# A change to a kernel

A Trainium2 kernel in raw Bass. Each change is traced through the code before it is run; then its result is given, and at the end why.

## The inputs

The reference program's inputs, by name, type and shape:

~~~text
L0_attn_x: float32 [8, 256, 128]
L0_attn_norm_weight: float32 [128]
L0_attn_Wk: float32 [64, 128]
L0_attn_Wv: float32 [128, 128]
L0_attn_Wq: float32 [64, 128]
L0_attn_eta: float32 [64]
L0_attn_Wout: float32 [128, 128]
L0_ffn_Wqkv: float32 [6, 128, 3072]
L0_ffn_q_scale: float32 [6, 64]
L0_ffn_k_scale: float32 [6, 64]
L0_ffn_Wo: float32 [6, 1024, 128]
L0_ffn_ln_g: float32 [6, 128]
L0_ffn_ln_b: float32 [6, 128]
L0_ffn_W1: float32 [6, 128, 682]
L0_ffn_b1: float32 [6, 682]
L0_ffn_W2: float32 [6, 341, 128]
L0_ffn_b2: float32 [6, 128]
~~~

## The kernel

This version passes the check below. Parts that the changes do not touch are left out, as marked.

~~~python
from contextlib import ExitStack
import numpy as np
import concourse.bass as bass
from concourse import mybir
from concourse.alu_op_type import AluOpType as ALU
ACT = mybir.ActivationFunctionType
AX = mybir.AxisListType
F32 = mybir.dt.float32
F32R = mybir.dt.float32r
BF16 = mybir.dt.bfloat16
BATCH, SEQ, DIM = 8, 256, 128
LAYERS, HEADS, HEAD_DIM, WINDOW = 6, 16, 64, 32
INNER = HEADS * HEAD_DIM
PAIRS = HEADS // 2
UNITS = PAIRS // 2
FFN = int(DIM * 4 * 2 / 3)
CHUNKS = [(0, 128), (128, 128), (256, FFN - 256)]
TOKENS = BATCH * SEQ
WINDOWS = SEQ // WINDOW
MASKED = -1e30
NORM_FLOOR = 1e-24
LN_SHIFT = 2.0 ** 20
SMALLS = 13
EPS = 1e-5
def tables():
# ... lines 26 to 47 left out
    mask = np.tile(mask.transpose(1, 0, 2)[:, :, None, :], (1, 1, 4, 1))
# ... lines 49 to 68 left out
MEM = 64
STEPS = 16
STEPS1 = STEPS + 1
MEM_SIZE = MEM * DIM
EPS_RMS, ETA_MIN = 1e-6, 1e-6
MEM_COLS = 2 * MEM + 2 * DIM + 2
GRAM = 2 * STEPS1 + STEPS
# ... lines 76 to 82 left out
CONST_COLS = SEQUENCE0 + BATCH
class Count:
    def __init__(self, layer, stack):
        self.layer, self.stack = layer, stack
    def __call__(self, per, b, k):
        return self.layer * (per * BATCH) + (per * (BATCH * LAYERS * self.stack + b + 2) + k + 1)
    def x(self, b):
        return self.layer * BATCH + (BATCH * (LAYERS + 1) * self.stack + b + 1)
def build(nc, xT, w_qk, w_v, w_o, w_1, w_2, smalls, mem_w, consts, maskc, out, stacks=2, layers=LAYERS):
    x2 = nc.dram_tensor("x2", (DIM, TOKENS), F32, kind="Internal").ap()
    ctx = ExitStack()
    with ctx:
        def sb(name, shape, dt=F32):
            return ctx.enter_context(nc.sbuf_tensor(name, shape, dt))
        def ps(name, cols):
            return ctx.enter_context(nc.psum_tensor(name, [128, cols], F32))
        def sem(name):
            return ctx.enter_context(nc.semaphore(name))
# ... lines 101 to 122 left out
        def sb(name, shape, dt=F32):
            return ctx2.enter_context(nc.sbuf_tensor(name, shape, dt))
# ... lines 125 to 167 left out
        bank_c = ps("bank_c", 512)
        bank_r = ps("bank_r", 512)
# ... lines 170 to 173 left out
        c_full, r_full = sem("c_full"), sem("r_full")
# ... lines 175 to 184 left out
        wvl_done, sum_done = sem("wvl_done"), sem("sum_done")
# ... lines 186 to 191 left out
        xl_done = sem("xl_done")
# ... lines 193 to 195 left out
        wl_done, rots_done = sem("wl_done"), sem("rots_done")
# ... lines 197 to 203 left out
        def chunk_buffers():
            alloc = ExitStack()
            def sb(name, shape):
                return alloc.enter_context(nc.sbuf_tensor(name, shape, F32))
# ... lines 208 to 231 left out
        NCH = SEQ // STEPS
# ... lines 233 to 244 left out
        ROOTS = 2 * STEPS
        GP0 = BATCH * STEPS
        SUMS0 = GP0 + STEPS * STEPS1
        ALL_X = BATCH * (layers + 1)
        class Chunk:
            def __init__(self, it, p):
                self.it, self.p = it, p
            def __call__(self, per, k, ahead=0):
                return self.it * (2 * per) + (per * (self.p + ahead + 2) + k + 1)
# ... lines 254 to 258 left out
            def gram(done):
                sp.wait_ge(gram_done, done(1, 0))
                for b in range(BATCH):
                    sp.dma_start(g.gram_b[b:b + 1, done.p, :, :], g.gram_s[:, GRAM * b:GRAM * b + GRAM]).then_inc(gram_in, 16)
# ... lines 263 to 272 left out
        def mid_pe(pe):
# ... lines 274 to 276 left out
            for c in range(4):
                cols = slice(512 * c, 512 * c + 512)
                pe.wait_ge(mv, 8 * c + 1)
                pe.matmul(bank_c[:, :], mean_w, g.x1[:, cols], start=True, stop=True).then_inc(mp, 1)
                for k_ in (1, 4):
                    pe.wait_ge(ma, 9 * c + k_)
                    pe.matmul(bank_c[:, :], mean_w, g.msq[:, :], start=True, stop=True).then_inc(mp, 1)
                pe.wait_ge(mv, 8 * c + 4)
                pe.matmul(bank_r[0:64, :], wk_T, g.yn[:, cols], start=True, stop=True).then_inc(mp, 1)
                pe.matmul(bank_t[0:64, :], wq_T, g.yn[:, cols], start=True, stop=True).then_inc(mp, 1)
                pe.matmul(bank_m[:, :], wv_T, g.yn[:, cols], start=True, stop=True).then_inc(mp, 1)
# ... lines 288 to 306 left out
            with pe.Fori(0, NCH // 2) as it:
                for p in range(2):
# ... lines 309 to 336 left out
                    pe.matmul(bank_c[0:64, 272:272 + BATCH], g.ones8[:, :], g.diag[:, :], start=True, stop=True)
                    pe.transpose(bank_c[0:STEPS1, 256:256 + BATCH], g.cf[:, :], ident[0:BATCH, 0:BATCH]).then_inc(cf_full, 1)
                    pe.wait_ge(scaled_done2, done(1, 0))
                    pe.wait_ge(rows_done, done(2, 1))
# ... lines 341 to 346 left out
            for c in range(4):
# ... lines 348 to 354 left out
                if c:
                    pe.wait_ge(fin_dve, 2 * c)
                pe.matmul(bank_r[:, :], wout_T, g.mem_T[:, :], start=True, stop=True).then_inc(fin_pe, 1)
        def mid_act(act):
            for s, per in ((rows_done, 2), (gram_done, 1), (gp_done, 1), (root_done, ROOTS)):
                act.sem_inc(s, 2 * per)
            act.preload_act_table_set("natural_log_exp_and_others")
            for c in range(4):
                cols = slice(512 * c, 512 * c + 512)
                for r in range(2):
                    act.wait_ge(mv, 8 * c + 2 + r)
                    act.activation(g.msq[:, :], x[:, cols], ACT.Square).then_inc(ma, 1)
                    act.wait_ge(mp, 6 * c + 2 + r)
                    act.activation(g.mlog[:, :], bank_c[:, :], ACT.Ln, bias=(eps, eps_rms)[r]).then_inc(ma, 1)
                    act.wait_ge(ma, 9 * c + 3 * r + 2)
                    if r:
# ... lines 371 to 400 left out
            with act.Fori(0, NCH // 2) as it:
                for p in range(2):
                    done = Chunk(it, p)
                    act.wait_ge(gp_full, done(1, 0))
                    act.activation(g.gp_s[:, :], bank_r[0:STEPS1, 0:BATCH * STEPS], ACT.Copy).then_inc(gp_done, 1)
                    for i in range(STEPS):
                        act.wait_ge(want_root, done(ROOTS, 2 * i))
# ... lines 408 to 412 left out
            for c in range(4):
                act.wait_ge(fin_pe, 2 * c + 1)
                if c:
                    act.wait_ge(fin_pe, 2 * c)
                act.activation(g.mem_T[:, :], bank_c[:, :], ACT.Copy).then_inc(fin_act, 1)
        def mid_pool(pool):
            for s, per in ((prep_in, 3), (coef_done, 1)):
# ... lines 420 to 422 left out
            PER = 12
# ... lines 424 to 426 left out
                def step(ins):
                    ins.then_inc(coef_step, 1)
                    n[0] += 1
                    pool.wait_ge(coef_step, base + n[0])
# ... lines 431 to 463 left out
        def mid_dve(dve):
            for s, per in ((want_root, ROOTS), (yt_done, 1), (ysq_done, 2), (by_step_done, 1), (cf_done, 2), (scaled_done2, 1), (m_done, 1)):
                dve.sem_inc(s, 2 * per)
            for c in range(4):
# ... lines 468 to 473 left out
                dve.wait_ge(mv, 8 * c + 1)
                dve.tensor_tensor(x[:, cols], g.x1[:, cols], bank_c[:, :], ALU.subtract).then_inc(mv, 1)
                dve.wait_ge(ma, 9 * c + 3)
                dve.wait_ge(mv, 8 * c + 2)
# ... lines 478 to 509 left out
            def chunk(done, base):
                p, n = done.p, [0]
                def step(ins):
                    ins.then_inc(dve_step, 1)
                    n[0] += 1
                    return n[0]
                def need(k):
                    dve.wait_ge(dve_step, base + k)
                def stt(out, in0, scalar, in1, op0, op1):
                    return dve.scalar_tensor_tensor(out=out, in0=in0, scalar=scalar, in1=in1, op0=op0, op1=op1)
                dve.wait_ge(y_full, done(1, 0))
                dve.tensor_copy(g.yt[:, :, :], bank_c[:, 0:2 * STEPS * BATCH].rearrange("p (b j) -> p b j", b=BATCH)).then_inc(yt_done, 1)
                dve.wait_ge(yt_done, done(1, 0))
                dve.tensor_tensor(g.ysq[:, 0, :, :], g.yt[:, :, 0:STEPS], g.yt[:, :, 0:STEPS], ALU.mult).then_inc(ysq_done, 1)
# ... lines 524 to 598 left out
            for c in range(4):
                cols = slice(512 * c, 512 * c + 512)
                dve.wait_ge(fin_pe, 2 * c + 2)
                dve.tensor_tensor(x[:, cols], x[:, cols], bank_r[:, :], ALU.add).then_inc(fin_dve, 1)
                dve.wait_ge(fin_dve, 2 * c + 1)
                dve.tensor_tensor(x[:, cols], x[:, cols], g.x1[:, cols], ALU.add).then_inc(fin_dve, 1)
        block = ctx.enter_context(nc.Block())
        def layer_of(layer, stack):
            return layer + LAYERS * stack
        VALUE_COPIES = (8, 8, 7, 7)
        def roles(b, last):
            nxt = b + 1 if b + 1 < BATCH or not last else None
            return nxt, b >= 0 and (b < BATCH or not last), b - 1 if b >= 1 else None
        @block.sync
        def _(sp):
# ... lines 614 to 619 left out
            for stack in range(stacks):
                if stack:
                    mid_sp(sp)
                def project_weights(layer, n, c):
                    if not isinstance(n, int) or n + c:
                        sp.wait_ge(wl_done, n * UNITS + c)
                    sp.dma_start(raw[:, c % 2, :], w_qk[layer, :, c * INNER:(c + 1) * INNER]).then_inc(raw_in[c % 2], 16)
                    if c == 1:
                        if not isinstance(n, int) or n:
                            sp.wait_ge(wvl_done, n)
                        sp.dma_start(wv_next[:, :], w_v[layer]).then_inc(wv_in, 16)
                        if not isinstance(n, int) or n:
                            sp.wait_ge(rots_done, n * 4)
                        sp.dma_start(qk_scales[:, :], smalls[layer, :, 0:4]).then_inc(scales_in, 16)
                def ffn_weights(layer, done):
                    sp.wait_ge(f_full, done(7, -1, 0))
                    sp.dma_start(wo[:, :, :], w_o[layer].rearrange("(c p) n -> p c n", p=128)).then_inc(wo_in, 16)
                    sp.wait_ge(f_full, done(7, -1, 5))
                    sp.dma_start(w1[:, :], w_1[layer]).then_inc(w1_in, 16)
                    sp.wait_ge(f_full, done(7, -1, 6))
                    sp.dma_start(w2[:, 0:2, :], w_2[layer, 0:256, :].rearrange("(c p) n -> p c n", p=128)).then_inc(w2_in, 16)
                    sp.dma_start(w2[0:FFN - 256, 2, :], w_2[layer, 256:FFN, :]).then_inc(w2_in, 16)
                    sp.wait_ge(x_ready, done.x(7))
                    sp.dma_start(small[:, :], smalls[layer, :, 4:]).then_inc(small_in, 16)
# ... lines 644 to 656 left out
                def slots(layer, streams, last):
                    done = Count(layer, stack)
                    nth = layer_of(layer, stack)
                    for b in streams:
                        nxt, _, _ = roles(b, last)
                        for i in range(4):
                            if b == 1 and i == 0:
                                ffn_weights(layer, done)
                            if not last and (b, i) in NEXT_WEIGHTS:
                                project_weights(layer + 1, nth + 1, NEXT_WEIGHTS[b, i])
                            if nxt is not None:
                                place_values(nxt, i, done)
                NEXT_WEIGHTS = {(2, 0): 0, (2, 1): 1, (6, 1): 2, (6, 2): 3}
# ... lines 670 to 688 left out
        def _(pe):
# ... lines 690 to 693 left out
            pe.wait_ge(setup, 6)
            def project(done, b, u, kind, which, bank, full):
                p = b % 2
                n = 2 * u + kind
                if kind == 0:
                    if which == 0:
                        pe.wait_ge(rq_done, done(4, b, u - 1))
                    else:
                        pe.wait_ge(kn_done, done(4, b, u - 1))
                else:
                    pe.wait_ge(prod_done, done(16, b, 4 * u + which))
                    if which == 0:
                        pe.wait_ge(sq_done, done(8, b, 2 * u))
                for a in range(2):
                    at = u * INNER + ((2 * kind + which) * 2 + a) * 128
                    w = slice(at, at + 128)
                    dst = bank[:, a * SEQ:(a + 1) * SEQ]
                    pe.matmul(dst, wh[:, w], xh[:, p, :], start=True, stop=False)
                    pe.matmul(dst, wl[:, w], xh[:, p, :], start=False, stop=False)
                    last = pe.matmul(dst, wh[:, w], xl[:, p, :], start=False, stop=True)
                last.then_inc(full, 1)
            def values(done, b, m, before):
                p, (j, e) = b % 2, divmod(m, 2)
                before()
                t, w = slice(128 * j, 128 * j + 128), slice(512 * e, 512 * e + 512)
                pe.matmul(bank_m[:, :], xh[:, p, t], wvh[:, w], start=True, stop=False)
                pe.matmul(bank_m[:, :], xh[:, p, t], wvl[:, w], start=False, stop=False)
                pe.matmul(bank_m[:, :], xl[:, p, t], wvh[:, w], start=False, stop=True).then_inc(v_full, 1)
            def norms(done, b, u):
                pe.wait_ge(sq_done, done(8, b, 2 * u + 1))
                pe.wait_ge(o_done, done(4, b - 1, u - 1))
                for a in range(2):
                    for kind in range(2):
                        last = pe.matmul(bank_o[32 * kind:32 * kind + 32, SEQ:2 * SEQ], head_sum[:, a, :], sq[:, kind, a, :],
                                         start=(a == 0), stop=(a == 1))
                last.then_inc(nsum_full, 1)
            def spread_norms(done, b, u):
                pe.wait_ge(rnorml_done, done(4, b, u))
                pe.wait_ge(prod_done, done(16, b, 4 * u + 3))
                for a in range(2):
                    pe.matmul(bank_r[:, a * SEQ:(a + 1) * SEQ], spread[32:64, a, :], rnormh[32:64, :], start=True, stop=False)
                    last = pe.matmul(bank_r[:, a * SEQ:(a + 1) * SEQ], spread[32:64, a, :], rnorml[32:64, :],
                                     start=False, stop=True)
                last.then_inc(spread_full, 1)
                for j in range(2):
                    last = pe.transpose(bank_c[:, SEQ + 32 * j:SEQ + 32 * j + 32], rnorm[0:32, 128 * j:128 * j + 128],
                                        ident[0:32, 0:32])
                last.then_inc(rqt_full, 1)
            def scores(done, b, i):
                p, j, oct_ = b % 2, i // 2, i % 2
                half = 256 * (i % 2)
                pe.wait_ge(kn_done, done(4, b, 2 * oct_ + 1))
                pe.wait_ge(qadd_done, done(4, b, 2 * oct_ + 1))
                pe.wait_ge(diff_done, done(4, b, i - 2))
                for e in range(2):
                    pe.matmul(bank_s[:, 512 * e + half:512 * e + half + 256], identb[:, :], mask[:, j, :],
                              start=True, stop=False, skip_group_check=True)
                for c in range(4):
                    for g in range(4):
                        t = 128 * j + WINDOW * g
                        lo = 0 if t == 0 else WINDOW
                        n = WINDOW + lo
                        for e in range(2):
                            rows = slice(64 * e, 64 * e + 64)
                            s0 = 512 * e + half + 64 * c + WINDOW - lo
                            last = pe.matmul(bank_s[32 * g:32 * g + 32, s0:s0 + n],
                                             q[rows, p, 4 * oct_ + c, t:t + WINDOW], k[rows, p, 4 * oct_ + c, t - lo:t + WINDOW],
                                             start=False, stop=True, skip_group_check=True)
                last.then_inc(s_full, 1)
            def probs_T(done, b, i):
                pe.wait_ge(prob_done, done(4, b, i))
                pe.wait_ge(ot_done, done(4, b, i - 1))
                for c in range(4):
                    last = pe.transpose(bank_t[:, 128 * c:128 * c + 128], prob[:, i % 2, 128 * c:128 * c + 128], ident)
                last.then_inc(pt_full, 1)
# ... lines 769 to 785 left out
            def out_T(done, b, i):
                pe.wait_ge(o_done, done(4, b, i))
                pe.wait_ge(pt_done, done(4, b, i))
                for c in range(4):
                    last = pe.transpose(bank_t[:, 128 * c:128 * c + 128], o[:, i % 2, 128 * c:128 * c + 128], ident)
                last.then_inc(ot_full, 1)
            def ffn(done, b, step, before):
                before()
                if step == 0:
                    pe.wait_ge(ot_done, done(4, b, 3))
                    for c in range(PAIRS):
                        last = pe.matmul(bank_m[:, 0:SEQ], wo[:, c, :], oT[:, c, :], start=(c == 0), stop=(c == PAIRS - 1))
                elif step in (1, 2):
                    if step == 1:
                        pe.wait_ge(fs_done, done(2, b, 1))
                    else:
                        pe.wait_ge(fq_done, done(1, b, 0))
                    last = pe.matmul(bank_m[:, 0:SEQ], mean_w, (fs if step == 1 else fq)[:, :], start=True, stop=True)
                elif step < 6:
                    c0, n = CHUNKS[step - 3]
                    if step == 3:
                        pe.wait_ge(fn_done, done(1, b, 0))
                    pe.matmul(bank_m[0:n, 0:SEQ], w1[:, c0:c0 + n], fn[:, :], start=True, stop=True)
                    last = pe.matmul(bank_m[0:n, SEQ:2 * SEQ], w1[:, FFN + c0:FFN + c0 + n], fn[:, :], start=True, stop=True)
                else:
                    pe.wait_ge(hid_done, done(3, b, 2))
                    for c, (_, n) in enumerate(CHUNKS):
                        last = pe.matmul(bank_m[:, 0:SEQ], w2[0:n, c, :], hid[0:n, c, :], start=(c == 0), stop=(c == 2))
                last.then_inc(f_full, 1)
            for stack in range(stacks):
                if stack:
                    mid_pe(pe)
                for c in range(TOKENS // 512):
                    for h in range(2):
# ... lines 820 to 827 left out
                        else:
                            pe.wait_ge(pro_act, (stack * 4 + c) * 3 + 1)
                            src = sq[:, 0, :, :].rearrange("p a t -> p (a t)")
                        pe.matmul(bank_c[:, :], mean_w, src, start=True, stop=True).then_inc(pro_pe, 1)
                pe.wait_ge(pro_dve, (stack * 4 + 4) * 2)
                pe.wait_ge(setup, 6 + 3 * stack)
                def slots(layer, streams, last):
                    done = Count(layer, stack)
                    nth = layer_of(layer, stack)
                    used = {"m": None}
                    def m_free():
                        if used["m"] is None:
                            pe.wait_ge(x_ready, done.x(7))
                            if streams[0] == 1:
                                pe.wait_ge(v_done, done(4, 1, 3))
                        else:
                            pe.wait_ge(*used["m"])
                    def V(b, w):
                        values(done, b, w, m_free)
                        used["m"] = (v_done, done(4, b, w))
                    def F(b, step):
                        ffn(done, b, step, m_free)
                        used["m"] = [(x1_done, done(1, b, 0)), (fc_done, done(1, b, 0)), (fl_done, done(1, b, 0)),
                                     (hid_done, done(3, b, 0)), (hid_done, done(3, b, 1)), (hid_done, done(3, b, 2)),
                                     (x_ready, done.x(b + BATCH))][step]
                    for b in streams:
                        nxt, att, prev = roles(b, last)
                        for i in range(4):
                            if att:
                                scores(done, b, i)
                            if prev is not None and i > 0:
                                if prev == 0 and i == 2:
                                    pe.wait_ge(w1_in, nth * 16 + 16)
                                F(prev, [None, 1, 3, 5][i])
                            if nxt is not None:
                                if i == 0:
                                    pe.wait_ge(xl_done, done(1, nxt, 0))
                                if nxt % BATCH == 0:
                                    pe.wait_ge(wl_done, (nth + nxt // BATCH) * UNITS + i + 2)
                                project(done, nxt, i, 0, 0, bank_c, c_full)
                                project(done, nxt, i, 0, 1, bank_r, r_full)
                            if att and i:
                                out_T(done, b, i - 1)
                            elif i == 0 and prev is not None:
                                out_T(done, prev, 3)
                            if nxt is not None:
                                if nxt % BATCH == 0 and i == 0:
                                    pe.wait_ge(wvl_done, nth + nxt // BATCH + 1)
                                V(nxt, i)
                                project(done, nxt, i, 1, 0, bank_c, c_full)
                                project(done, nxt, i, 1, 1, bank_r, r_full)
                            if att:
                                probs_T(done, b, i)
                            if nxt is not None:
                                norms(done, nxt, i)
                            if prev is not None:
                                if prev == 0 and i == 0:
                                    pe.wait_ge(wo_in, nth * 16 + 16)
                                if prev == 0 and i == 3:
                                    pe.wait_ge(w2_in, nth * 32 + 32)
                                F(prev, [0, 2, 4, 6][i])
                            if att:
                                attend(done, b, i, nxt is not None)
                            if nxt is not None:
                                spread_norms(done, nxt, i)
                slots(0, range(-1, 1), False)
                if layers > 1:
                    with pe.Fori(0, layers - 1) as layer:
                        slots(layer, range(1, BATCH + 1), False)
                slots(layers - 1, range(1, BATCH + 1), True)
        @block.scalar
        def _(act):
            for s, per in ((sq_done, 8), (log_done, 4), (rnorm_done, 4), (v_done, 4), (prob_done, 4), (pt_done, 4),
                           (ot_done, 4), (xh_done, 1), (fq_done, 1), (fl_done, 1), (fr_done, 1), (gelu_done, 3)):
                act.sem_inc(s, 2 * per)
            act.wait_ge(const_in, 32)
            act.preload_act_table_set("natural_log_exp_and_others")
            for stack in range(stacks):
                if stack:
                    mid_act(act)
                for c in range(TOKENS // 512):
# ... lines 909 to 912 left out
                    act.wait_ge(pro_pe, at * 2 + 2)
                    act.activation(diff[:, 0, :], bank_c[:, :], ACT.Ln, bias=eps).then_inc(pro_act, 1)
                    act.wait_ge(pro_act, at * 3 + 2)
                    act.activation(diff[:, 1, :], diff[:, 0, :], ACT.Exp, scale=-0.5).then_inc(pro_act, 1)
                def slots(layer, streams, last):
                    done = Count(layer, stack)
                    nth = layer_of(layer, stack)
                    def to_xh(b):
                        act.wait_ge(xs_done, done(2, b, 1))
                        act.wait_ge(r_full, done(8, b - 2, 7))
                        act.wait_ge(v_full, done(4, b - 2, 3))
                        act.activation(xh[:, b % 2, :], xs[:, b % 2, :], ACT.Copy).then_inc(xh_done, 1)
                    def square(b, u, kind):
                        act.wait_ge(c_full, done(8, b, 2 * u + kind))
                        if kind == 0:
                            act.wait_ge(nsum_full, done(4, b, u - 1))
                        act.activation(sq[:, kind, :, :], bank_c[:, :].rearrange("p (a t) -> p a t", a=2), ACT.Square)\
                            .then_inc(sq_done, 1)
                    def values_out(b, m):
                        act.wait_ge(v_full, done(4, b, m))
                        used, of = (m - 2, b) if m >= 2 else (m + 2, b - 1)
                        act.wait_ge(v_in[used], done(16 * VALUE_COPIES[used], of, 16 * VALUE_COPIES[used] - 1))
                        act.activation(v_rows_s[:, m % 2, :], bank_m[:, :], ACT.Copy).then_inc(v_done, 1)
                    def rnorms(b, u):
                        act.wait_ge(clamp_done, done(4, b, u))
                        act.activation(nlog[:, :], nsum[:, :], ACT.Ln).then_inc(log_done, 1)
                        act.wait_ge(log_done, done(4, b, u))
                        act.wait_ge(rqt_full, done(4, b, u - 1))
                        act.activation(rnormh[:, :], nlog[:, :], ACT.Exp, bias=norm_bias, scale=-0.5)
                        act.activation(rnorm[:, :], nlog[:, :], ACT.Exp, bias=norm_bias, scale=-0.5).then_inc(rnorm_done, 1)
                    def exps(b, i):
                        act.wait_ge(scaled_done, done(4, b, i))
                        act.wait_ge(pt_full, done(4, b, i - 2))
                        act.wait_ge(sum_done, done(4, b, i - 2))
                        act.activation(prob[:, i % 2, :], diff[:, i % 2, :], ACT.Exp).then_inc(prob_done, 1)
                    def probs_out(b, i):
                        act.wait_ge(pt_full, done(4, b, i))
                        act.wait_ge(o_full, done(4, b, i - 2))
                        act.activation(probT[:, i % 2, :], bank_t[:, :], ACT.Copy).then_inc(pt_done, 1)
                    def out_out(b, i):
                        act.wait_ge(ot_full, done(4, b, i))
                        act.wait_ge(f_full, done(7, b - 1, 0))
                        j, oct_ = i // 2, i % 2
                        act.activation(oT[:, 4 * oct_:4 * oct_ + 4, 128 * j:128 * j + 128],
                                       bank_t[:, :].rearrange("p (c t) -> p c t", c=4), ACT.Copy).then_inc(ot_done, 1)
                    def gelu(b, c):
                        n = CHUNKS[c][1]
                        act.wait_ge(f_full, done(7, b, 3 + c))
                        act.wait_ge(hid_done, done(3, b, c - 1))
                        act.activation(gl[0:n, :], bank_m[0:n, SEQ:2 * SEQ], ACT.Gelu, bias=small[0:n, 6 + c:7 + c])\
                            .then_inc(gelu_done, 1)
                    def fvar(b):
                        act.wait_ge(f_full, done(7, b, 2))
                        act.wait_ge(fm_done, done(1, b - 1, 0))
                        act.activation(fl[:, :], bank_m[:, 0:SEQ], ACT.Ln, bias=eps).then_inc(fl_done, 1)
                        act.wait_ge(fl_done, done(1, b, 0))
                        act.activation(fr[:, :], fl[:, :], ACT.Exp, scale=-0.5).then_inc(fr_done, 1)
                    def split(n, u, stream, i):
                        act.wait_ge(raw_in[u % 2], n * 32 + 16 * (u // 2 + 1))
                        act.wait_ge(r_full, done(8, stream, 2 * i + 1))
                        act.activation(wh[:, u * INNER:(u + 1) * INNER], raw[:, u % 2, :], ACT.Copy).then_inc(wh_done, 1)
                    def next_wv(n, stream):
                        act.wait_ge(wv_in, n * 16 + 16)
                        act.wait_ge(v_full, done(4, stream, 3))
                        act.activation(wvh[:, :], wv_next[:, :], ACT.Copy).then_inc(wvh_done, 1)
                    if streams[0] < 0:
                        to_xh(0)
                        for u in range(UNITS):
                            split(nth, u, -1, 3)
                            if u == 0:
                                next_wv(nth, -1)
                    for b in streams:
                        nxt, att, prev = roles(b, last)
                        for i in range(4):
                            if prev is not None and i == 2:
                                gelu(prev, 0)
                                act.preload_act_table_set("natural_log_exp_and_others")
                            if nxt is not None:
                                square(nxt, i, 0)
                            if prev is not None and i == 1:
                                act.wait_ge(fc_done, done(1, prev, 0))
                                act.wait_ge(f_full, done(7, prev - 1, 2))
                                act.activation(fq[:, :], fc[:, :], ACT.Square).then_inc(fq_done, 1)
                            if att and i:
                                out_out(b, i - 1)
                            elif i == 0 and prev is not None:
                                out_out(prev, 3)
                            if att:
                                exps(b, i)
                            if nxt is not None:
                                square(nxt, i, 1)
                                values_out(nxt, i)
                            if att:
                                probs_out(b, i)
                            if nxt is not None:
                                rnorms(nxt, i)
                            if prev is not None:
                                if i == 1:
                                    fvar(prev)
                                if i == 2:
                                    gelu(prev, 1)
                                    gelu(prev, 2)
                                    act.preload_act_table_set("natural_log_exp_and_others")
                            if i == 1 and (b + 2 < BATCH or not last):
                                to_xh(b + 2)
                            if nxt == BATCH - 1 and not last:
                                split(nth + 1, i, nxt, i)
                                if i == 3:
                                    next_wv(nth + 1, nxt)
                slots(0, range(-1, 1), False)
                if layers > 1:
                    with act.Fori(0, layers - 1) as layer:
                        slots(layer, range(1, BATCH + 1), False)
                slots(layers - 1, range(1, BATCH + 1), True)
        @block.vector
        def _(dve):
            for s, per in ((prod_done, 16), (clamp_done, 4), (rnorml_done, 4), (rq_done, 4), (kn_done, 4), (max_done, 4), (diff_done, 4),
                           (sum_done, 4), (rsum_done, 4), (o_done, 4), (xl_done, 1), (x1_done, 1), (fs_done, 2), (fc_done, 1),
                           (fm_done, 1), (fn_done, 1), (hid_done, 3), (xs_done, 2)):
                dve.sem_inc(s, 2 * per)
            dve.sem_inc(wl_done, 1)
            dve.wait_ge(const_in, 32)
            dve.tensor_copy(identb[:, :], ident).then_inc(setup, 1)
            dve.tensor_copy(mask[:, :, :], xo[:, :].rearrange("p (f n) -> p f n", f=2)).then_inc(setup, 1)
            dve.tensor_copy(spread_r[:, :], const[0:64, SPREAD0:BIAS0]).then_inc(setup, 1)
            dve.wait_ge(setup, 3)
            for stack in range(stacks):
                if stack:
                    mid_dve(dve)
                    dve.wait_ge(coef_done, NCH + 3)
# ... lines 1043 to 1050 left out
                for c in range(TOKENS // 512):
# ... lines 1052 to 1054 left out
                    if c == 0:
                        dve.wait_ge(*((x2_out, 16) if stack else (x_in, 16)))
                    dve.tensor_tensor(xc, xc, bank_c[:, :], ALU.subtract).then_inc(pro_dve, 1)
                    dve.wait_ge(pro_act, at * 3 + 3)
                    dve.wait_ge(pro_dve, at * 2 + 1)
# ... lines 1060 to 1062 left out
                def slots(layer, streams, last):
                    done = Count(layer, stack)
                    nth = layer_of(layer, stack)
                    def shift_tokens(b):
                        dve.wait_ge(x_ready, done.x(b))
                        dve.wait_ge(xl_done, done(1, b - 2, 0))
                        p, at = b % 2, SEQ * (b % BATCH)
                        dve.tensor_copy(xs[0:64, p, :], x[0:64, at:at + SEQ]).then_inc(xs_done, 1)
                        dve.tensor_copy(xs[64:128, p, 1:], x[64:128, at:at + SEQ - 1]).then_inc(xs_done, 1)
                    def to_xl(b):
                        dve.wait_ge(xh_done, done(1, b, 0))
                        dve.tensor_tensor(xl[:, b % 2, :], xs[:, b % 2, :], xh[:, b % 2, :].bitcast(F32), ALU.subtract)\
                            .then_inc(xl_done, 1)
                    def product(b, u, kind, which):
                        bank, full = ((bank_c, c_full), (bank_r, r_full))[which]
                        dve.wait_ge(full, done(8, b, 2 * u + kind))
                        if which == 0:
                            dve.wait_ge(sq_done, done(8, b, 2 * u + kind))
                            dve.wait_ge((qadd_done, kadd_done)[kind], done(4, b, u - 1))
                        table = rots[:, 2 * kind + which, :].unsqueeze(1).to_broadcast([128, 2, SEQ])
                        dve.tensor_tensor(prod[:, 2 * kind + which, :, :], bank[:, :].rearrange("p (a t) -> p a t", a=2),
                                          table, ALU.mult).then_inc(prod_done, 1)
                    def clamp(b, u):
                        dve.wait_ge(nsum_full, done(4, b, u))
                        dve.wait_ge(rnorm_done, done(4, b, u - 1))
                        dve.tensor_scalar(nsum[:, :], bank_o[0:64, SEQ:2 * SEQ], NORM_FLOOR, LN_SHIFT, ALU.max, ALU.mult)\
                            .then_inc(clamp_done, 1)
                    def low_norms(b, u):
                        dve.wait_ge(rnorm_done, done(4, b, u))
                        dve.tensor_tensor(rnorml[:, :], rnorm[:, :], rnormh[:, :].bitcast(F32), ALU.subtract).then_inc(rnorml_done, 1)
                    def norms_out(b, u):
                        dve.wait_ge(rqt_full, done(4, b, u))
                        if u == 0:
                            dve.wait_ge(scaled_done, done(4, b - 2, 3))
                        dve.tensor_copy(rq[:, b % 2, :, 4 * u:4 * u + 4],
                                        bank_c[:, SEQ:SEQ + 64].rearrange("p (j h) -> p j h", j=2)[:, :, 0:4])\
                            .then_inc(rq_done, 1)
                        dve.wait_ge(spread_full, done(4, b, u))
                        dve.wait_ge(kadd_done, done(4, b, u))
                        ku = k[:, b % 2, 2 * u:2 * u + 2, :]
                        dve.tensor_tensor(ku, ku, bank_r[:, :].rearrange("p (a t) -> p a t", a=2), ALU.mult)\
                            .then_inc(kn_done, 1)
                    def shift_scores(b, i):
                        half = 256 * (i % 2)
                        s4 = bank_s[:, :].rearrange("p (e n) -> p e n", e=2)[:, :, half:half + 256]\
                            .rearrange("p e (c k) -> p e c k", c=4)
                        m = smax[:, i % 2, :].rearrange("p (e c) -> p e c", e=2)
                        dve.wait_ge(s_full, done(4, b, i))
                        dve.tensor_reduce(m, s4, AX.X, ALU.max).then_inc(max_done, 1)
                        dve.wait_ge(max_done, done(4, b, i))
                        dve.wait_ge(prob_done, done(4, b, i - 2))
                        d = diff[:, i % 2, :].rearrange("p (c e k) -> p e c k", c=4, e=2)
                        for e in range(2):
                            last = dve.tensor_tensor(d[:, e, :, :], s4[:, e, :, :],
                                                     m[:, e, :].unsqueeze(2).to_broadcast([128, 4, 64]), ALU.subtract)
                        last.then_inc(diff_done, 1)
# ... lines 1119 to 1135 left out
                    def ffn(b, step):
                        xb = x[:, SEQ * b:SEQ * b + SEQ]
                        dve.wait_ge(f_full, done(7, b, step))
                        if step == 0:
                            dve.tensor_tensor(xb, xb, bank_m[:, 0:SEQ], ALU.add).then_inc(x1_done, 1)
                            dve.wait_ge(x1_done, done(1, b, 0))
                            dve.tensor_copy(fs[0:64, :], xb[0:64, :]).then_inc(fs_done, 1)
                            dve.tensor_copy(fs[64:128, 1:], xb[64:128, 0:SEQ - 1]).then_inc(fs_done, 1)
                        elif step == 1:
                            dve.wait_ge(fs_done, done(2, b, 1))
                            dve.tensor_tensor(fc[:, :], fs[:, :], bank_m[:, 0:SEQ], ALU.subtract).then_inc(fc_done, 1)
                        elif step == 2:
                            dve.wait_ge(fr_done, done(1, b, 0))
                            dve.tensor_tensor(fc[:, :], fc[:, :], fr[:, :], ALU.mult).then_inc(fm_done, 1)
                            dve.wait_ge(fm_done, done(1, b, 0))
                            if b == 0:
                                dve.wait_ge(small_in, nth * 16 + 16)
                            dve.tensor_scalar(fn[:, :], fc[:, :], small[:, 0:1], small[:, 1:2], ALU.mult, ALU.add)\
                                .then_inc(fn_done, 1)
                        elif step < 6:
                            c, n = step - 3, CHUNKS[step - 3][1]
                            dve.wait_ge(gelu_done, done(3, b, c))
                            dve.scalar_tensor_tensor(out=hid[0:n, c, :], in0=bank_m[0:n, 0:SEQ], scalar=small[0:n, 3 + c:4 + c],
                                                     in1=gl[0:n, :], op0=ALU.add, op1=ALU.mult).then_inc(hid_done, 1)
                        else:
                            dve.scalar_tensor_tensor(out=xb, in0=bank_m[:, 0:SEQ], scalar=small[:, 2:3], in1=xb,
                                                     op0=ALU.add, op1=ALU.add).then_inc(x_ready, 1)
                    def split(n, u):
                        dve.wait_ge(wh_done, n * UNITS + u + 1)
                        sec = slice(u * INNER, (u + 1) * INNER)
                        dve.tensor_tensor(wl[:, sec], raw[:, u % 2, :], wh[:, sec].bitcast(F32), ALU.subtract)\
                            .then_inc(wl_done, 1)
                    def split_wv(n):
                        dve.wait_ge(wvh_done, n + 1)
                        dve.tensor_tensor(wvl[:, :], wv_next[:, :], wvh[:, :].bitcast(F32), ALU.subtract).then_inc(wvl_done, 1)
                    def rotary(n):
                        dve.wait_ge(scales_in, n * 16 + 16)
                        for t in range(4):
                            dve.tensor_scalar(rots[:, t, :], rot[:, t, :], qk_scales[:, t:t + 1], None, ALU.mult)\
                                .then_inc(rots_done, 1)
                        dve.wait_ge(rots_done, n * 4 + 4)
                    if streams[0] < 0:
                        shift_tokens(0)
                        to_xl(0)
                        split(nth, 0)
                        split_wv(nth)
                        rotary(nth)
                        for u in range(1, UNITS):
                            split(nth, u)
                    for b in streams:
                        nxt, att, prev = roles(b, last)
                        for i in range(4):
                            if i == 0 and (b + 2 < BATCH or not last):
                                shift_tokens(b + 2)
                            if att:
                                shift_scores(b, i)
                            if prev is not None and i > 0:
                                ffn(prev, [None, 1, 3, 5][i])
                            if nxt is not None:
                                for kind in range(2):
                                    for which in range(2):
                                        product(nxt, i, kind, which)
                                clamp(nxt, i)
                            if nxt is not None:
                                low_norms(nxt, i)
                            if prev is not None:
                                ffn(prev, [0, 2, 4, 6][i])
                            if att:
                                out_norm(b, i)
                            if nxt is not None:
                                norms_out(nxt, i)
                            if i == 1 and (b + 2 < BATCH or not last):
                                to_xl(b + 2)
                            if nxt == BATCH - 1 and not last:
                                split(nth + 1, i)
                                if i == 3:
                                    split_wv(nth + 1)
                                    rotary(nth + 1)
                slots(0, range(-1, 1), False)
                if layers > 1:
                    with dve.Fori(0, layers - 1) as layer:
                        slots(layer, range(1, BATCH + 1), False)
                slots(layers - 1, range(1, BATCH + 1), True)
            dve.wait_ge(x_ready, BATCH * (LAYERS + 1) * (stacks - 1) + BATCH * (layers + 1))
            for c in range(4):
                cols = slice(512 * c, 512 * c + 512)
                dve.wait_ge(xo_in, 16 * c + 16)
                dve.scalar_tensor_tensor(out=x[:, cols], in0=x[:, cols], scalar=0.5, in1=xo[:, :], op0=ALU.mult, op1=ALU.add)\
                    .then_inc(end_dve, 1)
        @block.gpsimd
        def _(pool):
# ... lines 1227 to 1229 left out
            for stack in range(stacks):
                if stack:
                    mid_pool(pool)
                def slots(layer, streams, last):
                    done = Count(layer, stack)
                    def scale_scores(b, i):
                        pool.wait_ge(diff_done, done(4, b, i))
                        if i < 2:
                            pool.wait_ge(rq_done, done(4, b, 3))
                        d = diff[:, i % 2, :].rearrange("p (h k) -> p h k", k=64)
                        r = rq[:, b % 2, i // 2, 8 * (i % 2):8 * (i % 2) + 8].unsqueeze(2).to_broadcast([128, 8, 64])
                        pool.tensor_tensor(d, d, r, ALU.mult).then_inc(scaled_done, 1)
                    def rotate(b, u, kind):
                        pool.wait_ge(prod_done, done(16, b, 4 * u + 2 * kind + 1))
                        pool.wait_ge(s_full, done(4, b - 2, 3))
                        dst = (q, k)[kind][:, b % 2, 2 * u:2 * u + 2, :]
                        pool.tensor_tensor(dst, prod[:, 2 * kind, :, :], prod[:, 2 * kind + 1, :, :], ALU.add)\
                            .then_inc((qadd_done, kadd_done)[kind], 1)
                    for b in streams:
                        nxt, att, _ = roles(b, last)
                        for i in range(4):
                            if att:
                                scale_scores(b, i)
                            if nxt is not None:
                                rotate(nxt, i, 0)
                                rotate(nxt, i, 1)
# ... lines 1256 to 1261 left out
def layout(inputs):
# ... lines 1263 to 1265 left out
    def swapped(w, axis):
        parts = np.split(w, w.shape[axis] // half, axis)
        return np.concatenate([parts[i ^ 1] for i in range(len(parts))], axis)
    wq, wk, wv = np.split(wqkv, 3, -1)
    wv = wv.reshape(LAYERS, DIM, PAIRS, 2, HEAD_DIM).transpose(0, 1, 3, 2, 4).reshape(LAYERS, DIM, INNER)
    w_qk = np.stack([w.reshape(LAYERS, DIM, UNITS, -1) for w in (wq, swapped(wq, 2), wk, swapped(wk, 2))], 3)
    w_qk = w_qk.reshape(LAYERS, DIM, 4 * INNER)
    qs, ks = a["L0_ffn_q_scale"], a["L0_ffn_k_scale"]
# ... lines 1274 to 1290 left out
def kernel(**inputs):
# ... lines 1292 to 1295 left out
    for name, a in layout(inputs).items():
        a = np.ascontiguousarray(a)
        arrays[f"in_{name}"] = a
        args.append(nc.dram_tensor(f"in_{name}", a.shape, mybir.dt.from_np(a.dtype), kind="ExternalInput").ap())
    args.append(nc.dram_tensor("out", (DIM, TOKENS), F32, kind="ExternalOutput").ap())
# ... lines 1301 to 1304 left out
~~~

## The check

Each version is built for the chip and then run in the instruction-level simulator with its race detector on. The run must end, and the outputs must be finite and agree with the reference within bounds. A version can fail by a data race, a semaphore race, a deadlock, NaN or inf, wrong values, a read of memory that it has not written, or a refusal by the build. The simulator fills memory that was never written with NaN and refuses most reads of bytes that still belong to an earlier tile. The race detector takes semaphore waits and drains, with what follows from them, as order. Queue order serves between TensorE's matmuls and transposes, except in the row-tile case below; on another engine it does not order a compute instruction's write after an earlier compute instruction's read, whatever the distance. It also counts as data races, when nothing orders them, two engines on one PSUM bank and 32-partition quadrant, reads included; two matmuls from different row tiles of one tiling mode into one bank and quadrant; and two Pool instructions in which different Q7 cores both read or both write the same 16 partitions, the cores being counted from each operand's start partition. A wait on an engine's compute instruction covers its earlier compute instructions. Most reads of SBUF or PSUM bytes last written under another tensor's name are refused, padding included.

## Change 1, to the kernel above

~~~diff
--- before.py
+++ after.py
@@ -855,25 +855,25 @@
                         for i in range(4):
                             if att:
                                 scores(done, b, i)
+                            if nxt is not None:
+                                if i == 0:
+                                    pe.wait_ge(xl_done, done(1, nxt, 0))
+                                if nxt % BATCH == 0 and i == 0:
+                                    pe.wait_ge(wvl_done, nth + nxt // BATCH + 1)
+                                if nxt % BATCH == 0:
+                                    pe.wait_ge(wl_done, (nth + nxt // BATCH) * UNITS + i + 2)
+                                V(nxt, i)
+                                project(done, nxt, i, 0, 0, bank_c, c_full)
+                                project(done, nxt, i, 0, 1, bank_r, r_full)
                             if prev is not None and i > 0:
                                 if prev == 0 and i == 2:
                                     pe.wait_ge(w1_in, nth * 16 + 16)
                                 F(prev, [None, 1, 3, 5][i])
-                            if nxt is not None:
-                                if i == 0:
-                                    pe.wait_ge(xl_done, done(1, nxt, 0))
-                                if nxt % BATCH == 0:
-                                    pe.wait_ge(wl_done, (nth + nxt // BATCH) * UNITS + i + 2)
-                                project(done, nxt, i, 0, 0, bank_c, c_full)
-                                project(done, nxt, i, 0, 1, bank_r, r_full)
                             if att and i:
                                 out_T(done, b, i - 1)
                             elif i == 0 and prev is not None:
                                 out_T(done, prev, 3)
                             if nxt is not None:
-                                if nxt % BATCH == 0 and i == 0:
-                                    pe.wait_ge(wvl_done, nth + nxt // BATCH + 1)
-                                V(nxt, i)
                                 project(done, nxt, i, 1, 0, bank_c, c_full)
                                 project(done, nxt, i, 1, 1, bank_r, r_full)
                             if att:
@@ -984,11 +984,12 @@
                     for b in streams:
                         nxt, att, prev = roles(b, last)
                         for i in range(4):
-                            if prev is not None and i == 2:
-                                gelu(prev, 0)
+                            if nxt is not None:
+                                values_out(nxt, i)
+                                square(nxt, i, 0)
+                            if prev is not None and i >= 2:
+                                gelu(prev, (0, 2)[i - 2])
                                 act.preload_act_table_set("natural_log_exp_and_others")
-                            if nxt is not None:
-                                square(nxt, i, 0)
                             if prev is not None and i == 1:
                                 act.wait_ge(fc_done, done(1, prev, 0))
                                 act.wait_ge(f_full, done(7, prev - 1, 2))
@@ -1001,7 +1002,6 @@
                                 exps(b, i)
                             if nxt is not None:
                                 square(nxt, i, 1)
-                                values_out(nxt, i)
                             if att:
                                 probs_out(b, i)
                             if nxt is not None:
@@ -1009,10 +1009,9 @@
                             if prev is not None:
                                 if i == 1:
                                     fvar(prev)
+                                    act.preload_act_table_set("gelu_and_others")
                                 if i == 2:
                                     gelu(prev, 1)
-                                    gelu(prev, 2)
-                                    act.preload_act_table_set("natural_log_exp_and_others")
                             if i == 1 and (b + 2 < BATCH or not last):
                                 to_xh(b + 2)
                             if nxt == BATCH - 1 and not last:
@@ -1189,12 +1188,14 @@
                                 shift_tokens(b + 2)
                             if att:
                                 shift_scores(b, i)
+                            if nxt is not None:
+                                for which in range(2):
+                                    product(nxt, i, 0, which)
                             if prev is not None and i > 0:
                                 ffn(prev, [None, 1, 3, 5][i])
                             if nxt is not None:
-                                for kind in range(2):
-                                    for which in range(2):
-                                        product(nxt, i, kind, which)
+                                for which in range(2):
+                                    product(nxt, i, 1, which)
                                 clamp(nxt, i)
                             if nxt is not None:
                                 low_norms(nxt, i)
~~~

### Trace

1. Hunks, in order.
 - PE `slots`: the `xl_done`, `wvl_done` and `wl_done` waits, `V(nxt, i)` (bank_m) and the two kind-0 `project` calls (bank_c, bank_r) move ahead of the odd `F` (bank_m). Kind-1 projects stay after `out_T`.
 - ACT, slot head: `values_out(nxt, i)` then `square(nxt, i, 0)` come first. `gelu(prev, 0)` at i=2 and `gelu(prev, 2)` at i=3 follow, each with a preload.
 - ACT: the old `values_out` after `square(nxt, i, 1)` goes.
 - ACT: a gelu preload comes after `fvar`; `gelu(prev, 2)` and its preload leave the end of i=2.
 - DVE: the two kind-0 products precede the odd `ffn`; kind 1 stays after it.

2. Can V read operands that are not ready? V reads xh, xl, wvh and wvl. `pe.wait_ge(xl_done, done(1, nxt, 0))` precedes it at i=0, and `to_xl` waits on `xh_done`, so both are covered. For nxt=0 or 8, `wvl_done >= nth + nxt // BATCH + 1` also precedes V(nxt, 0). `split_wv` waits on `wvh_done`, so wvh is covered as well. For nxt=8 the producer runs at b=6, i=3, and the wait is at b=7, i=0.

3. Does a weight or xh overwrite get loose? `next_wv` waits `v_full, done(4, stream, 3)`, and V counts once per slot in the same order. `split` waits `r_full, done(8, stream, 2 * i + 1)`, the kind-1 bank_r project of that slot, issued last. `to_xh` keeps both `r_full(b-2, 7)` and `v_full(b-2, 3)`. The TensorE page states that matmuls complete in program order, so these ticks still cover earlier reads.

4. bank_m rotation. In a middle trip (b=3, nxt=4, prev=2) at i=0, V(4,0) waits on the `x_ready` of stream 1's step 6, and F(2,0) waits on v_done(4,0). At i=1, V(4,1) waits `x1_done`; F(2,1) waits v_done(4,1); F(2,2) waits `fc_done`. At i=2, V waits `fl_done`, F3 waits v_done(4,2), and F4 waits hid_done 0. At i=3, V waits hid_done 1, F5 waits v_done(4,3), and F6 waits hid_done 2. Each entry in `used` names the consumer of the immediately preceding writer. After F2, ACT's Ln is the only bank_m reader: DVE's step 2 reads only fc and fr. After F3, `hid_done` follows `gelu_done`, so both readers are covered. The Trainium skill's PSUM page calls for guarding by bank and quadrant, and this chain does that.

5. Edges of that chain. At b=-1, `used` is None and V(0,0) waits `x_ready >= done.x(7)`, 8 in layer 0. At a Fori iteration starting at b=1, the first bank_m use is still V(2,0). It waits on done.x(7) = 8L+8, which is stream 7 of layer L-1, and on v_done(1,3). Both the last F(7,6) and the first layer's last V(1,3) are covered. When nxt is None, F follows F through `used` alone.

6. Stack 1: V(0,0) now comes before the projects' `rq_done` and `kn_done` waits, and mid_pe wrote bank_m. Are mid readers finished? PE waits `pro_dve, (stack * 4 + 4) * 2` first. DVE reaches that after `mid_dve`, and its prologue waits `pro_act`, which ACT raises after `mid_act`. Ticks cover each engine's earlier instructions, so readers on either engine are ordered. Unseen mid lines are not needed for that.

7. Could the projects moved before F collide? `project` keeps `rq_done(b, u-1)` for bank_c and `kn_done(b, u-1)` for bank_r. Those follow the DVE reads of the transposes and the spread, so the 32-row spread matmuls into bank_r and the 128-row project are separated by a semaphore. F touches only bank_m.

8. Deadlock at i=1. PE: scores, V, q0, q1, F1. ACT: values_out releases F1 and square releases DVE's product. DVE: q products, then ffn 1 raises `fc_done`; ACT's fq proceeds; PE's k projects wait on prod_done of q only; DVE's k products follow. `norms` needs sq_done 2u+1, which is ACT after exps. exps needs Pool's scaled_done, which needs the earlier `shift_scores`. F2 waits on fq_done, already raised. No cycle.

9. Deadlock at i=2 and i=3. `gelu(prev, 0)` waits f_full step 3. PE issues F3 after q1, and F3 waits on v_done(nxt,2), which ACT raises first, and on fn_done from slot 1. DVE's q products need square, which ACT ran before gelu; then ffn 3 gets gelu_done. `gelu(prev, 1)` stays late and waits hid_done 0 and F4. At i=3 `gelu(prev, 2)` waits F5 and hid_done 1. DVE raises hid_done 1 in slot 2 at ffn 4, after low_norms, whose rnorms precede gelu 1 on ACT. F5 needs v_done(nxt,3), raised by ACT at the slot head. Then ffn 5 lets F6 run. This closes too, and with nxt None it only loses waits.

10. gl and v_rows_s. Each gelu waits hid_done of chunk c-1, so DVE has finished reading the single gl buffer, across streams too (`done(3, b, -1)`). `values_out` keeps its `v_in[used]` wait on all copies from two slots earlier. `place_values` is left out, but its order on the queue is unchanged. The sp waits ahead of it that are printed, such as `wl_done` for c=2 at (6,1), need DVE's split at the end of (6,0), which no later values_out blocks: values_out(7,1) waits on stream 6's copies.

11. Is WAR lost in the DVE reorder? `prod` slots are guarded by `qadd_done`/`kadd_done` at u-1 in the which=0 call. Pool raises these in the previous slot. fc, fn, fs and hid writes keep their order among themselves and their f_full waits.

12. Activation tables. After fvar, `gelu_and_others` is loaded. The instructions before gelu 0 are Copy and Square. At i=3 gelu 2 follows gelu 1 with only Copy and Square between, then the log set returns before exps. A load needed between is inserted by the compiler per the skill's ScalarE page, as gelu 1 after the log set already required. The set name is one that page lists.

13. Weighing. The riskiest new access is V writing bank_m ahead of the odd F. `pe.wait_ge(*used["m"])` closes it, with `xl_done` and `wvl_done` ahead. The remaining doubt is hidden `attend` and `place_values`, whose order did not change. The forecast is that the version passes.

Verdict before the run: it passes the check (chance of passing: 90 in 100).

### Result

The version passed the check.

## Why change 1 passed

A near version deadlocked:

~~~text
DeadlockException: Deadlock detected!
simulate(): machine quiescent with 13 timeline(s) still parked — deadlock:
  Core 0: ACT waits for PE, PE waits for ACT.
  The program has branches, so an instruction said to be still to come may never run.
  Core 0: ACT is stuck at I-21741 (RegisterAlu, just before kernel.py:962): f_full (Sem106) is 19 and must be >= 20. PE I-2551 (Matmult, kernel.py:797) adds 1 on each pass of its loop, and PE is stuck in that loop at I-2984; 223 more instructions would add to it.
[cut]
~~~

From that version to this one:

~~~diff
--- before.py
+++ after.py
@@ -988,6 +988,6 @@
                                 values_out(nxt, i)
                                 square(nxt, i, 0)
-                            if prev is not None and i == 2:
-                                gelu(prev, 0)
+                            if prev is not None and i >= 2:
+                                gelu(prev, (0, 2)[i - 2])
                                 act.preload_act_table_set("natural_log_exp_and_others")
                             if prev is not None and i == 1:
@@ -1013,6 +1013,4 @@
                                 if i == 2:
                                     gelu(prev, 1)
-                                    gelu(prev, 2)
-                                    act.preload_act_table_set("natural_log_exp_and_others")
                             if i == 1 and (b + 2 < BATCH or not last):
                                 to_xh(b + 2)
~~~

The change puts V(nxt, 3) ahead of step 5 of `ffn` on bank_m, so the easiest break is a cycle between PE and ACT at i=3. Before step 5, `pe.wait_ge(*used["m"])` now waits for `v_done` of V(nxt, 3), which ACT raises in `values_out(nxt, i)` at the head of i=3.

The near version still ran `gelu(prev, 2)` at the end of i=2. Its wait `f_full, done(7, b, 3 + c)` needs step 5, so ACT could not reach the `values_out` that PE needed. The message fits: for stream 0 of layer 0, done(7, 0, 5) = 7·2 + 5 + 1 = 20, and 19 means that steps 0 to 4 had run. The message names ACT and PE and the `f_full` wait; that PE stood at step 5's `v_done` wait is likely, since its wait is not printed.

`gelu(prev, (0, 2)[i - 2])` puts gelu 2 at i=3, after `values_out` and `square`, so `v_done` rises first. In the earlier passing kernel a late-i=2 gelu 2 was safe because PE issued step 5 before V(nxt, 3), waiting only for `hid_done` of chunk 1. The deciding rule comes from the code: ACT runs its stream in order, and a wait there must not need anything that ACT itself raises later.

On a chip. No chip run of this version is shown, and a pass in the simulator leaves that open.

The trace in hindsight. Step 9 decided it: "F5 needs v_done(nxt,3), raised by ACT at the slot head", with gelu 2 after it and `hid_done` of chunk 1 raised in slot 2. Step 8 has false words: "PE's k projects wait on prod_done of q only". The which=0 project also has `pe.wait_ge(sq_done, done(8, b, 2 * u))`; that is the kind-0 square, early on ACT, so the conclusion stands. Step 4's words "DVE's step 2 reads only fc and fr" leave out `small[:, 0:1]` and `small[:, 1:2]`, which that step also reads; neither is bank_m, so its point stands. Steps 10 and 13 leave `place_values` and `attend` as unseen; the pass settles both for the simulator. The trace did not single out gelu 2's old place as the deadlock risk, though it ran the new one correctly.

To carry over. When a matmul is moved ahead of another on a shared PSUM bank, follow the bank's new handover semaphore to the engine that raises it, and check that this engine does not first wait for the matmul that was pushed back.
